# A change to a kernel

A Trainium2 kernel in Tile for eight cores. Each change is traced through the code before it is run; then its result is given, and at the end why.

## The reference

~~~python
import numpy as np
import jax
import jax.numpy as jnp
def _softmax(x, axis=-1):
    return jax.nn.softmax(x, axis=axis)
def _gelu(x):
    return jax.nn.gelu(x, approximate=True)
def _silu(x):
    return jax.nn.silu(x)
def _sigmoid(x):
    return jax.nn.sigmoid(x)
def _layernorm(x, axis=-1, eps=1e-05):
    m = jnp.mean(x, axis=axis, keepdims=True)
    v = jnp.var(x, axis=axis, keepdims=True)
    return (x - m) / jnp.sqrt(v + eps)
def _scatter_add(tgt, idx, src, axis=0):
    return tgt.at[idx].add(src)
def _segment_sum(src, seg, n):
    return jax.ops.segment_sum(src, seg, n)
kernel_name = 'mk_xattn_seq_d1_seqx_r2_59d396'
def setup_float32(seed: int=0):
    np.random.seed(seed)
    _w = jnp.asarray
    def _rec_inputs():
        import jax
        import jax.numpy as jnp
        _rk = jax.random.key(0)
        x = -0.0001548 + 1 * jax.random.normal(jax.random.fold_in(_rk, 1), (16, 100, 640), jnp.float32)
        _lenS = 100 - jax.random.randint(jax.random.fold_in(_rk, 7), (16,), 0, max(1, 100 // 4) + 1, jnp.int32)
        _lenS2 = 722 - jax.random.randint(jax.random.fold_in(_rk, 8), (16,), 0, max(1, 722 // 4) + 1, jnp.int32)
        _ctx_768P = jax.random.normal(jax.random.fold_in(_rk, 11), (16, 16, 384), jnp.float32)
        _ctx_768c = jax.random.dirichlet(jax.random.fold_in(_rk, 511), 0.3 * jnp.ones((16,), jnp.float32), (16, 722))
        _ctx_768t = jnp.einsum('bsk,bkd->bsd', _ctx_768c, _ctx_768P)
        _ctx_768t = _ctx_768t * jax.lax.rsqrt(jnp.mean(jnp.square(_ctx_768t)) + 1e-12) * 0.953939
        ctx_768 = 0.00141353 + 0.998943 * (_ctx_768t + 0.3 * jax.random.normal(jax.random.fold_in(_rk, 611), (16, 722, 384), jnp.float32))
        return (x, ctx_768)
    x, ctx_768 = _rec_inputs()
    def _L0_xattn_setup():
        import jax, jax.numpy as jnp
        import numpy as np
        HEADS = 8
        NUM_TOKENS = 4
        CROSS_ATTENTION_DIM = 384
        def _mha(q, k, v, heads=HEADS):
            B, Sq, H = q.shape
            Sk = k.shape[1]
            d = H // heads
            qh = q.reshape(B, Sq, heads, d).transpose(0, 2, 1, 3)
            kh = k.reshape(B, Sk, heads, d).transpose(0, 2, 1, 3)
            vh = v.reshape(B, Sk, heads, d).transpose(0, 2, 1, 3)
            scores = jnp.einsum('bhqd,bhkd->bhqk', qh, kh) * jnp.asarray(d, q.dtype) ** (-0.5)
            probs = jax.nn.softmax(scores, axis=-1)
            out = jnp.einsum('bhqk,bhkd->bhqd', probs, vh)
            return out.transpose(0, 2, 1, 3).reshape(B, Sq, H)
        key = jax.random.key(0)
        ks = jax.random.split(key, 10)
        B, S, H, CAD, T = (4, 512, 640, CROSS_ATTENTION_DIM, NUM_TOKENS)
        sc = 0.02
        return {'hidden_states': jax.random.normal(ks[0], (B, S, H), jnp.float32), 'encoder_hidden_states': jax.random.normal(ks[1], (B, 77 + T, CAD), jnp.float32), 'Wq': jax.random.normal(ks[2], (H, H), jnp.float32) * sc, 'Wk': jax.random.normal(ks[3], (CAD, H), jnp.float32) * sc, 'Wv': jax.random.normal(ks[4], (CAD, H), jnp.float32) * sc, 'Wq_ca': jax.random.normal(ks[5], (T, H), jnp.float32) * sc, 'Wk_ca': jax.random.normal(ks[6], (CAD, H), jnp.float32) * sc, 'Wv_ca': jax.random.normal(ks[7], (CAD, H), jnp.float32) * sc, 'Wout': jax.random.normal(ks[8], (H, H), jnp.float32) * sc, 'b_out': jnp.zeros((H,), jnp.float32)}
    _L0_xattn_all = _L0_xattn_setup()
    _L0_xattn_in = {k: v for k, v in _L0_xattn_all.items() if k in ('Wq', 'Wk', 'Wv', 'Wq_ca', 'Wk_ca', 'Wv_ca', 'Wout', 'b_out')}
    del _L0_xattn_all
    return {'x': x, 'ctx_768': ctx_768, 'L0_xattn_Wq': _L0_xattn_in['Wq'], 'L0_xattn_Wk': _L0_xattn_in['Wk'], 'L0_xattn_Wv': _L0_xattn_in['Wv'], 'L0_xattn_Wq_ca': _L0_xattn_in['Wq_ca'], 'L0_xattn_Wk_ca': _L0_xattn_in['Wk_ca'], 'L0_xattn_Wv_ca': _L0_xattn_in['Wv_ca'], 'L0_xattn_Wout': _L0_xattn_in['Wout'], 'L0_xattn_b_out': _L0_xattn_in['b_out']}
def reference_float32(x, ctx_768, L0_xattn_Wq, L0_xattn_Wk, L0_xattn_Wv, L0_xattn_Wq_ca, L0_xattn_Wk_ca, L0_xattn_Wv_ca, L0_xattn_Wout, L0_xattn_b_out):
    import jax
    import jax.numpy as jnp
    def _L0_xattn_ref(hidden_states, encoder_hidden_states, Wq, Wk, Wv, Wq_ca, Wk_ca, Wv_ca, Wout, b_out):
        import jax, jax.numpy as jnp
        import numpy as np
        HEADS = 8
        NUM_TOKENS = 4
        CROSS_ATTENTION_DIM = 384
        def _mha(q, k, v, heads=HEADS):
            B, Sq, H = q.shape
            Sk = k.shape[1]
            d = H // heads
            qh = q.reshape(B, Sq, heads, d).transpose(0, 2, 1, 3)
            kh = k.reshape(B, Sk, heads, d).transpose(0, 2, 1, 3)
            vh = v.reshape(B, Sk, heads, d).transpose(0, 2, 1, 3)
            scores = jnp.einsum('bhqd,bhkd->bhqk', qh, kh) * jnp.asarray(d, q.dtype) ** (-0.5)
            probs = jax.nn.softmax(scores, axis=-1)
            out = jnp.einsum('bhqk,bhkd->bhqd', probs, vh)
            return out.transpose(0, 2, 1, 3).reshape(B, Sq, H)
        residual = hidden_states
        unet_size = residual.shape[1]
        end_pos = encoder_hidden_states.shape[1] - NUM_TOKENS
        enc = encoder_hidden_states[:, :end_pos, :]
        ca = encoder_hidden_states[:, end_pos:, :]
        query = hidden_states @ Wq
        keyt = enc @ Wk
        valt = enc @ Wv
        hs = _mha(query, keyt, valt)
        ca_q1 = jnp.einsum('btc,th->bch', ca, Wq_ca)
        indices = np.linspace(0, CROSS_ATTENTION_DIM - 1, unet_size).astype(np.int64)
        ca_q1 = ca_q1[:, indices, :]
        ca_hs1 = _mha(ca_q1, residual, residual)
        ca_q2 = ca_hs1 @ Wq
        ca_k2 = ca @ Wk_ca
        ca_v2 = ca @ Wv_ca
        ca_hs2 = _mha(ca_q2, ca_k2, ca_v2)
        out = hs + ca_hs2
        out = out @ Wout + b_out
        out = out + residual
        return out
    x = _L0_xattn_ref(x, ctx_768, L0_xattn_Wq, L0_xattn_Wk, L0_xattn_Wv, L0_xattn_Wq_ca, L0_xattn_Wk_ca, L0_xattn_Wv_ca, L0_xattn_Wout, L0_xattn_b_out)
    return x
_drawn_inputs = setup_float32
def setup_float32(seed=0):
    import zlib
    import numpy as np
    out = dict(_drawn_inputs(seed))
    spreads = {'L0_xattn_b_out': (0.0, 0.1)}
    factors = {'L0_xattn_Wq': 8.0, 'L0_xattn_Wk': 8.0, 'L0_xattn_Wq_ca': 8.0, 'L0_xattn_Wk_ca': 8.0}
    for name, (base, spread) in spreads.items():
        noise = np.random.default_rng([zlib.crc32(name.encode()), seed]).standard_normal(out[name].shape)
        drawn = base * np.exp(spread * noise) if base else spread * noise
        out[name] = jnp.asarray(drawn.astype(out[name].dtype))
    for name, factor in factors.items():
        out[name] = (out[name] * factor).astype(out[name].dtype)
    return out
def setup_inputs():
    return {k: jnp.asarray(v).astype(jnp.bfloat16) for k, v in setup_float32(0).items()}
def reference(**inputs):
    out = reference_float32(**{k: v.astype(jnp.float32) for k, v in inputs.items()})
    return jax.tree.map(lambda v: v.astype(jnp.bfloat16), out)
~~~

## The kernel

This version passes the check below.

~~~python
import numpy as np
import ml_dtypes
import concourse.bass as bass
from concourse import mybir
from concourse.bass_isa import ReduceOp
from concourse.libnrt import get_dma_mask_from_physical, logical_to_physical_core_id
from concourse.libnrt import PhysicalAddress
F32 = mybir.dt.float32
BF16 = mybir.dt.bfloat16
ACT = mybir.ActivationFunctionType
ALU = mybir.AluOpType
AX = mybir.AxisListType
ENG = mybir.EngineType
B = 2
S = 100
H = 640
C = 384
NH = 8
D = 80
NK = 718
NT = 4
KT = 6
KOFF = [0, 128, 256, 384, 512, 590]
SCALE = float(D) ** -0.5
PIECES = []
for _j in range(5):
    for _h in range(NH):
        lo, hi = max(128 * _j, D * _h), min(128 * _j + 128, D * _h + D)
        if lo < hi:
            PIECES.append((_j, _h))
NP = len(PIECES)
def input_shard_spec():
    chip = ("core_a", "core_b", "hbm")
    return {"x": (chip, None, None), "ctx_768": (chip, None, None)}
def _masks():
    p = np.arange(128)
    mq = np.zeros((128, NP), np.float32)
    for i, (j, h) in enumerate(PIECES):
        mq[(128 * j + p) // D == h, i] = SCALE
    mh = np.zeros((128, 5, NH), np.float32)
    for j in range(5):
        for h in range(NH):
            mh[(128 * j + p) // D == h, j, h] = 1.0
    b, r, h, t = p // 64, (p // 32) % 2, (p // 4) % 8, p % 4
    mr = np.zeros((128, B, NH), np.float32)
    mv = np.zeros((128, NH), np.float32)
    for hh in range(NH):
        for bb in range(B):
            mr[(b == bb) & (r == 0) & (h == hh), bb, hh] = SCALE
        mv[h == hh, hh] = 1.0
    tail = (p >= 50).astype(np.float32).reshape(128, 1)
    return np.concatenate(
        [mq, mh.reshape(128, -1), mr.reshape(128, -1), mv, tail], axis=1
    ).astype(np.float32)
def _sel():
    idx = np.linspace(0, C - 1, S).astype(np.int64)
    s = np.zeros((C, S), np.float32)
    s[idx, np.arange(S)] = 1.0
    return s.reshape(3, 128, S).transpose(1, 0, 2).reshape(128, 3 * S)
def kernel(tc, ins, outs):
    nc = tc.nc
    x, ctx = ins["x"], ins["ctx_768"]
    out = outs[0]
    cst16 = np.concatenate([np.eye(128, dtype=np.float32), _sel()], axis=1)
    cst16_d = nc.inline_tensor(cst16.astype(ml_dtypes.bfloat16), name="cst16")
    cst32_d = nc.inline_tensor(_masks(), name="cst32")
    NM = NP + 40 + 16 + 8 + 1
    with (
        tc.tile_pool(name="w", bufs=1) as wp,
        tc.tile_pool(name="wk", bufs=2) as kp,
        tc.psum_pool(name="ps", bufs=2) as pp,
    ):
        def persist(shape, dtype, name):
            return wp.tile(shape, dtype, name=name)
        ctxn = [persist([128, KT, C], BF16, f"ctxn{b}") for b in range(B)]
        cst = persist([128, 128 + 3 * S], BF16, "cst")
        msk = persist([128, NM], F32, "msk")
        wk = persist([128, 3, H], BF16, "wk")
        wv = persist([128, 3, H], BF16, "wv")
        wq = persist([128, 5, H], BF16, "wq")
        wo = persist([128, 5, H], BF16, "wo")
        wkca = persist([128, 3, H], BF16, "wkca")
        wvca = persist([128, 3, H], BF16, "wvca")
        wqca = persist([128, H], BF16, "wqca")
        xna = persist([S, B, H], BF16, "xna")
        xn = [xna[:, b, :] for b in range(B)]
        carep = persist([128, C], BF16, "carep")
        xa = [persist([S, NH, D + 1], BF16, f"xa{b}") for b in range(B)]
        bias = persist([S, H], BF16, "bias")
        ident = cst[:, 0:128]
        def sel(c):
            return cst[:, 128 + c * S : 128 + (c + 1) * S]
        o = 0
        mq = msk[:, o : o + NP]
        o += NP
        mh = msk[:, o : o + 40].rearrange("p (j h) -> p j h", j=5)
        o += 40
        mr = msk[:, o : o + 16].rearrange("p (b h) -> p b h", b=B)
        o += 16
        mv = msk[:, o : o + 8]
        o += 8
        mtail = msk[:, o : o + 1]
        def load_ctx(b, eng):
            eng.dma_start(
                out=ctxn[b][:, 0:5, :],
                in_=ctx[b, 0:640, :].rearrange("(t p) c -> p t c", p=128),
            )
            eng.dma_start(out=ctxn[b][0:82, 5, :], in_=ctx[b, 640:722, :])
        def load_w(t, name, eng):
            eng.dma_start(out=t[:], in_=ins[name][:, :].rearrange("(k p) n -> p k n", p=128))
        junk = persist([128, 512], BF16, "junk")
        nc.vector.memset(junk[:], 0.0)
        nc.vector.memset(wqca[:], 0.0)
        nc.scalar.dma_start(out=cst[:, 0:128], in_=cst16_d[:, 0:128])
        load_ctx(0, nc.sync)
        load_w(wk, "L0_xattn_Wk", nc.sync)
        nc.scalar.dma_start(out=xna[:], in_=x[:, :, :].rearrange("b s h -> s b h"))
        nc.scalar.dma_start(out=msk[:], in_=cst32_d[:, :])
        load_w(wq, "L0_xattn_Wq", nc.sync)
        for b in range(B):
            nc.scalar.dma_start(
                out=carep[b * 64 : b * 64 + 64, :],
                in_=ctx[b, NK : NK + NT, :].unsqueeze(0).to_broadcast([16, NT, C]),
            )
        nc.scalar.dma_start(out=wqca[0:NT, :], in_=ins["L0_xattn_Wq_ca"][:, :])
        nc.sync.dma_start(
            out=bias[:], in_=ins["L0_xattn_b_out"][:].unsqueeze(0).to_broadcast([S, H])
        )
        nc.sync.dma_start(out=cst[:, 128:], in_=cst16_d[:, 128:])
        load_w(wv, "L0_xattn_Wv", nc.sync)
        load_ctx(1, nc.sync)
        load_w(wkca, "L0_xattn_Wk_ca", nc.sync)
        load_w(wvca, "L0_xattn_Wv_ca", nc.sync)
        load_w(wo, "L0_xattn_Wout", nc.sync)
        ctxT = [persist([128, 3, NK + NT], BF16, f"ctxT{b}") for b in range(B)]
        kT = [persist([128, 5, NK], BF16, f"kT{b}") for b in range(B)]
        vv = [persist([128, KT, NH, D + 1], BF16, f"vv{b}") for b in range(B)]
        xT = persist([128, 5, B * S], BF16, "xT")
        qm = persist([128, NP, B, S], BF16, "qm")
        pT = [
            [persist([128, KT, 128], BF16, f"pT{b}_{h}") for h in range(NH)]
            for b in range(B)
        ]
        p1T = [persist([S, NH, 128], BF16, f"p1T{b}") for b in range(B)]
        xb = [persist([S, H], F32, f"xb{b}") for b in range(B)]
        p2c = [persist([S, 128], BF16, f"p2c{b}") for b in range(B)]
        p2T = [persist([128, S], BF16, f"p2T{b}") for b in range(B)]
        recv = [persist([S, 7, H], BF16, f"recv{b}") for b in range(B)]
        res = [persist([S, H], BF16, f"res{b}") for b in range(B)]
        for b in range(B):
            for h in range(NH):
                nc.vector.memset(pT[b][h][:, :, S:128], 0.0)
            nc.gpsimd.memset(p1T[b][:, :, S:128], 0.0)
            nc.gpsimd.memset(p2c[b][:], 0.0)
            nc.gpsimd.memset(vv[b][:, 0:5, :, D : D + 1], 1.0)
            nc.gpsimd.memset(xa[b][:, :, D : D + 1], 1.0)
        nc.gpsimd.memset(recv[0][:].rearrange("p b c -> p (b c)").bitcast(F32), 0.0)
        nc.vector.memset(recv[1][:].rearrange("p b c -> p (b c)").bitcast(F32), 0.0)
        for b in range(B):
            nc.gpsimd.tensor_copy(
                vv[b][:, 5, :, D : D + 1], mtail.unsqueeze(1).to_broadcast([128, NH, 1])
            )
            nc.gpsimd.tensor_copy(
                xa[b][:, :, 0:D], xn[b].rearrange("p (h d) -> p h d", h=NH)
            )
        def g_tile(dtype=F32):
            return pp.tile(
                [128, 512 if dtype == F32 else 1024], dtype, name="g", tag="g", bufs=4
            )
        def s_tile():
            return pp.tile([128, 2, 512], F32, name="s", tag="s", bufs=2)
        def copy(eng, o_, i_):
            if eng is nc.scalar:
                nc.scalar.copy(o_, i_)
            else:
                nc.vector.tensor_copy(o_, i_)
        mm = nc.tensor.matmul
        def st_ctxT(b, c, eng):
            ps = g_tile(BF16)
            for t in range(KT):
                n = 128 if t < 5 else 82
                nc.tensor.transpose(
                    ps[:, t * 128 : t * 128 + n],
                    ctxn[b][0:n, t, c * 128 : c * 128 + 128],
                    ident[0:n, 0:n],
                )
            copy(eng, ctxT[b][:, c, :], ps[:, 0 : NK + NT])
        def st_k(b, j, *engs):
            for half in range(2):
                ps = g_tile()
                for c in range(3):
                    mm(
                        ps[:, 0:359],
                        wk[:, c, j * 128 : j * 128 + 128],
                        ctxT[b][:, c, half * 359 : half * 359 + 359],
                        start=(c == 0),
                        stop=(c == 2),
                    )
                copy(engs[half], kT[b][:, j, half * 359 : half * 359 + 359], ps[:, 0:359])
        def st_v(b, t, *engs):
            for half in range(2):
                ps = g_tile()
                eng = engs[half]
                for c in range(3):
                    mm(
                        ps[:, 0:320],
                        ctxT[b][:, c, KOFF[t] : KOFF[t] + 128],
                        wv[:, c, half * 320 : half * 320 + 320],
                        start=(c == 0),
                        stop=(c == 2),
                    )
                o_ = vv[b][:, t, half * 4 : half * 4 + 4, 0:D]
                i_ = ps[:, 0:320].rearrange("p (h d) -> p h d", h=4)
                if t < 5:
                    copy(eng, o_, i_)
                elif eng is nc.scalar:
                    nc.scalar.activation(o_, i_, ACT.Copy, scale=mtail)
                else:
                    nc.vector.tensor_scalar(o_, i_, mtail, None, ALU.mult)
        def st_xT():
            ps = g_tile(BF16)
            for b in range(B):
                for k in range(5):
                    nc.tensor.transpose(
                        ps[:, k * 200 + b * S : k * 200 + b * S + S],
                        xn[b][:, k * 128 : k * 128 + 128],
                        ident[0:S, 0:S],
                    )
            copy(nc.vector, xT[:].rearrange("p k n -> p (k n)"), ps[:, 0:1000])
        def st_q(j):
            ps = g_tile()
            for k in range(5):
                mm(
                    ps[:, 0:200],
                    wq[:, k, j * 128 : j * 128 + 128],
                    xT[:, k, :],
                    start=(k == 0),
                    stop=(k == 4),
                )
            idx = [i for i, (jj, _) in enumerate(PIECES) if jj == j]
            p0, n = idx[0], len(idx)
            nc.vector.tensor_tensor(
                qm[:, p0 : p0 + n, :, :].rearrange("p n b q -> p n (b q)"),
                ps[:, 0:200].unsqueeze(1).to_broadcast([128, n, 200]),
                mq[:, p0 : p0 + n].unsqueeze(2).to_broadcast([128, n, 200]),
                ALU.mult,
            )
        pend = {}
        def st_s(b, h):
            ps = s_tile()
            pcs = [(i, j) for i, (j, hh) in enumerate(PIECES) if hh == h]
            for t in range(KT):
                for n, (i, j) in enumerate(pcs):
                    mm(
                        ps[:, t // 3, (t % 3) * S : (t % 3) * S + S],
                        kT[b][:, j, KOFF[t] : KOFF[t] + 128],
                        qm[:, i, b, :],
                        start=(n == 0),
                        stop=(n == len(pcs) - 1),
                    )
            mx = kp.tile([128, S], F32, name="mx", bufs=3)
            nc.vector.tensor_reduce(
                mx[:],
                ps[:, :, 0:300].rearrange("p a (t q) -> p q a t", t=3),
                AX.XY,
                ALU.max,
            )
            gx = kp.tile([128, S], F32, name="gx", bufs=3)
            nc.gpsimd.partition_all_reduce(gx[:], mx[:], 128, ReduceOp.max)
            pend[(b, h)] = (ps, gx)
        def st_e(b, h):
            ps, gx = pend.pop((b, h))
            sd = kp.tile([128, KT, S], F32, name="sd", bufs=3)
            nc.vector.tensor_tensor(
                sd[:].rearrange("p (a t) q -> p a t q", a=2),
                ps[:, :, 0:300].rearrange("p a (t q) -> p a t q", t=3),
                gx[:].unsqueeze(1).unsqueeze(1).to_broadcast([128, 2, 3, S]),
                ALU.subtract,
            )
            nc.scalar.activation(pT[b][h][:, :, 0:S], sd[:], ACT.Exp)
        hs = [None] * B
        hsT = [None] * B
        def st_pv(b, heads):
            ps = g_tile()
            if heads[0] == 0:
                hs[b] = kp.tile([S, H], BF16, name="hs")
            for i, h in enumerate(heads):
                for t in range(KT):
                    mm(
                        ps[:, i * 81 : i * 81 + 81],
                        pT[b][h][:, t, :],
                        vv[b][:, t, h, :],
                        start=(t == 0),
                        stop=(t == KT - 1),
                    )
            norm(ps, hs[b][:, heads[0] * D : (heads[-1] + 1) * D], len(heads))
        def norm(ps, dst, n):
            o4 = ps[0:S, 0 : n * 81].rearrange("p (h d) -> p h d", h=n)
            ri = kp.tile([S, n, 1], F32, name=f"ri{n}")
            nc.vector.reciprocal(ri[:], o4[:, :, D : D + 1])
            nc.vector.tensor_tensor(
                dst.rearrange("p (h d) -> p h d", h=n),
                o4[:, :, 0:D],
                ri[:].to_broadcast([S, n, D]),
                ALU.mult,
            )
        def st_hsT(b, js, eng):
            ps = g_tile()
            if js[0] == 0:
                hsT[b] = kp.tile([128, 5, S], BF16, name="hsT")
            n = len(js)
            for i, j in enumerate(js):
                mm(
                    ps[:, i * S : i * S + S],
                    hs[b][:, j * 128 : j * 128 + 128],
                    ident[0:S, 0:S],
                    start=True,
                    stop=False,
                )
                mm(
                    ps[:, i * S : i * S + S],
                    v2bd[:, j * 128 : j * 128 + 128],
                    p2T[b][:],
                    start=False,
                    stop=True,
                )
            copy(
                eng,
                hsT[b][:, js[0] : js[0] + n, :].rearrange("p j q -> p (j q)"),
                ps[:, 0 : n * S],
            )
        wps = {}
        def st_wo(b, half, js):
            if js[0] == 0:
                wps[(b, half)] = g_tile()
            ps2 = wps[(b, half)]
            hf = slice(half * 320, half * 320 + 320)
            for j in js:
                mm(
                    ps2[0:S, 0:320],
                    hsT[b][:, j, :],
                    wo[:, j, hf],
                    start=(j == 0),
                    stop=(j == 4),
                )
            if js[-1] == 4:
                nc.vector.tensor_tensor(
                    res[b][:, hf], ps2[0:S, 0:320], xb[b][:, hf], ALU.add
                )
        caT = persist([128, 3, 128], BF16, "caT")
        wbd = persist([128, 5, 4, NH, NT], BF16, "wbd")
        caG = [persist([128, NH, S], BF16, f"caG{b}") for b in range(B)]
        zz_l = persist([128, S], BF16, "zz_l")
        p1 = [None] * B
        hh1 = [None] * B
        k2bd = [persist([128, 5, NH, NT], BF16, f"k2bd{b}") for b in range(B)]
        v2bd = persist([128, H], BF16, "v2bd")
        hs1T = persist([128, 5, B * S], BF16, "hs1T")
        q2T = persist([128, 5, B * S], BF16, "q2T")
        def ca_T():
            psx = g_tile(BF16)
            for c in range(3):
                nc.tensor.transpose(
                    psx[:, c * 128 : c * 128 + 128], carep[:, c * 128 : c * 128 + 128], ident
                )
            copy(nc.scalar, caT[:].rearrange("p c n -> p (c n)"), psx[:, 0:384])
        def ca_w():
            ps = g_tile()
            for j in range(5):
                mm(
                    ps[:, j * NT : j * NT + NT],
                    wqca[:, j * 128 : j * 128 + 128],
                    ident[:, 0:NT],
                    start=True,
                    stop=True,
                )
            for r in range(4):
                nc.vector.tensor_tensor(
                    wbd[:, :, r, :, :],
                    ps[:, 0:20].rearrange("p (j t) -> p j t", j=5).unsqueeze(2).to_broadcast([128, 5, NH, NT]),
                    mh.unsqueeze(3).to_broadcast([128, 5, NH, NT]),
                    ALU.mult,
                )
        def ca_g():
            ps = g_tile()
            for c in range(3):
                mm(ps[:, 0:S], caT[:, c, :], sel(c), start=(c == 0), stop=(c == 2))
            copy(nc.scalar, zz_l[:], ps[:, 0:S])
        def ca_z():
            ps = g_tile()
            for j in range(5):
                mm(
                    ps[:, 0:200],
                    wbd[:, j, :, :, :].rearrange("p r h t -> p (r h t)"),
                    xT[:, j, :],
                    start=(j == 0),
                    stop=(j == 4),
                )
            for b in range(B):
                nc.vector.tensor_tensor(
                    caG[b][:],
                    ps[:, b * S : b * S + S].unsqueeze(1).to_broadcast([128, NH, S]),
                    mr[:, b, :].unsqueeze(2).to_broadcast([128, NH, S]),
                    ALU.mult,
                )
        def st_xb():
            for b in range(B):
                nc.vector.tensor_tensor(xb[b][:], xn[b], bias[:], ALU.add)
        def warm(n):
            ps = g_tile()
            for _ in range(n):
                mm(ps[:], junk[:, 0:128], junk[:], start=True, stop=True)
        def ca_kv():
            ps = g_tile()
            for j in range(5):
                for c in range(3):
                    mm(
                        ps[:, j * 8 : j * 8 + 8],
                        wkca[:, c, j * 128 : j * 128 + 128],
                        caT[:, c, :].rearrange("p (b g t) -> p b g t", b=B, g=16)[:, :, 0, :],
                        start=(c == 0),
                        stop=(c == 2),
                    )
            for b in range(B):
                nc.vector.tensor_tensor(
                    k2bd[b][:],
                    ps[:, 0:40].rearrange("p (j b t) -> p j b t", j=5, b=B)[:, :, b, :].unsqueeze(2).to_broadcast([128, 5, NH, NT]),
                    mh.unsqueeze(3).to_broadcast([128, 5, NH, NT]),
                    ALU.mult,
                )
            for half in range(2):
                ps = g_tile()
                for c in range(3):
                    mm(
                        ps[:, 0:320],
                        caT[:, c, :],
                        wvca[:, c, half * 320 : half * 320 + 320],
                        start=(c == 0),
                        stop=(c == 2),
                    )
                nc.vector.tensor_tensor(
                    v2bd[:, half * 320 : half * 320 + 320].rearrange("p (h d) -> p h d", h=4),
                    ps[:, 0:320].rearrange("p (h d) -> p h d", h=4),
                    mv[:, half * 4 : half * 4 + 4].unsqueeze(2).to_broadcast([128, 4, D]),
                    ALU.mult,
                )
        def ca_s1(b):
            p1[b] = kp.tile([S, NH, S], BF16, name="p1")
            for half in range(2):
                ps = g_tile()
                mm(
                    ps[0:S, 0:400],
                    zz_l[:],
                    caG[b][:, half * 4 : half * 4 + 4, :].rearrange("p h q -> p (h q)"),
                    start=True,
                    stop=True,
                )
                v = ps[0:S, 0:400].rearrange("p (h k) -> p h k", h=4)
                m1 = kp.tile([S, 4], F32, name="m1")
                nc.vector.tensor_reduce(m1[:], v, AX.X, ALU.max)
                d1 = kp.tile([S, 4, S], F32, name="d1")
                nc.vector.tensor_tensor(
                    d1[:], v, m1[:].unsqueeze(2).to_broadcast([S, 4, S]), ALU.subtract
                )
                nc.scalar.activation(p1[b][:, half * 4 : half * 4 + 4, :], d1[:], ACT.Exp)
        def ca_p1T(b):
            ps = g_tile(BF16)
            for h in range(NH):
                nc.tensor.transpose(ps[0:S, h * S : h * S + S], p1[b][:, h, :], ident[0:S, 0:S])
            copy(
                nc.scalar,
                p1T[b][:, :, 0:S],
                ps[0:S, 0:800].rearrange("p (h q) -> p h q", h=NH),
            )
        def ca_hs1(b):
            hh1[b] = kp.tile([S, H], BF16, name="h1")
            for half in range(2):
                ps = g_tile()
                for hh in range(4):
                    h = half * 4 + hh
                    mm(
                        ps[:, hh * 81 : hh * 81 + 81],
                        p1T[b][:, h, :],
                        xa[b][:, h, :],
                        start=True,
                        stop=True,
                    )
                norm(ps, hh1[b][:, half * 320 : half * 320 + 320], 4)
        def ca_hs1T(b):
            h1 = hh1[b]
            ps2 = g_tile(BF16)
            for k in range(5):
                nc.tensor.transpose(
                    ps2[:, k * S : k * S + S], h1[:, k * 128 : k * 128 + 128], ident[0:S, 0:S]
                )
            copy(
                nc.scalar,
                hs1T[:, :, b * S : b * S + S],
                ps2[:, 0:500].rearrange("p (k q) -> p k q", k=5),
            )
        def ca_q2(j):
            ps = g_tile()
            for k in range(5):
                mm(
                    ps[:, 0:200],
                    wq[:, k, j * 128 : j * 128 + 128],
                    hs1T[:, k, :],
                    start=(k == 0),
                    stop=(k == 4),
                )
            nc.scalar.mul(q2T[:, j, :], ps[:, 0:200], SCALE)
        def ca_s2():
            ps = g_tile()
            for b in range(B):
                for j in range(5):
                    mm(
                        ps[0:S, b * 32 : b * 32 + 32],
                        q2T[:, j, b * S : b * S + S],
                        k2bd[b][:, j, :, :].rearrange("p h t -> p (h t)"),
                        start=(j == 0),
                        stop=(j == 4),
                    )
            v = ps[0:S, 0:64].rearrange("p (g t) -> p g t", t=NT)
            m2 = kp.tile([S, 16], F32, name="m2")
            nc.vector.tensor_reduce(m2[:], v, AX.X, ALU.max)
            e2 = kp.tile([S, 16, NT], F32, name="e2")
            nc.vector.tensor_tensor(
                e2[:], v, m2[:].unsqueeze(2).to_broadcast([S, 16, NT]), ALU.subtract
            )
            nc.scalar.activation(e2[:], e2[:], ACT.Exp)
            l2 = kp.tile([S, 16], F32, name="l2")
            nc.vector.tensor_reduce(l2[:], e2[:], AX.X, ALU.add)
            r2 = kp.tile([S, 16], F32, name="r2")
            nc.vector.reciprocal(r2[:], l2[:])
            for b in range(B):
                nc.vector.tensor_tensor(
                    p2c[b][:, b * 64 : b * 64 + 32].rearrange("p (g t) -> p g t", t=NT),
                    e2[:, b * 8 : b * 8 + 8, :],
                    r2[:, b * 8 : b * 8 + 8].unsqueeze(2).to_broadcast([S, 8, NT]),
                    ALU.mult,
                )
        def ca_p2T():
            ps2 = g_tile(BF16)
            for b in range(B):
                nc.tensor.transpose(ps2[:, b * S : b * S + S], p2c[b][:], ident[0:S, 0:S])
            for b in range(B):
                copy(nc.scalar, p2T[b][:], ps2[:, b * S : b * S + S])
        groups = [list(range(8))]
        def send(cc, b):
            sem = cc.sems[b]
            for arm in tc.SwitchCoreId([ENG.Pool], n=512):
                rank = arm.logical % 8
                base = arm.logical - rank
                def phys(r):
                    return logical_to_physical_core_id(base + r, arm.node_id_4)
                root = PhysicalAddress.from_phys(phys(0), node_id=arm.node_id_4)
                if rank != 0:
                    cc.remote_dma(
                        recv[b][:, rank - 1, :],
                        res[b][:],
                        remote_sem=sem,
                        pid=root.pnc,
                        routing_id=arm.pa.rid,
                        dma_engine_mask=get_dma_mask_from_physical(arm.pa.phys, phys(0)),
                    )
                else:
                    total = sum(
                        get_dma_mask_from_physical(phys(r), phys(0)).bit_count()
                        for r in range(1, 8)
                    )
                    cc.wait_entry_barrier(synchronizes=[recv[0][:], recv[1][:]])
                    cc.wait_inc(sem, total, acquire=[recv[b][:]])
            nc.sync.dma_start(
                out=out[2:16, :, :].rearrange("(r b) q n -> b q r n", b=B)[b],
                in_=recv[b][:],
            )
        V, A = nc.vector, nc.scalar
        with tc.collective(replica_groups=groups, shared_outs=[recv[0][:], recv[1][:]], sems=2) as cc:
            with tc.manual_schedule(engines={ENG.PE, ENG.DVE, ENG.Activation, ENG.Pool}):
                warm(16)
                st_ctxT(0, 0, A)
                st_ctxT(0, 1, V)
                st_ctxT(0, 2, A)
                st_k(0, 0, A, V)
                st_xT()
                st_k(0, 1, A, V)
                st_k(0, 2, A, V)
                st_q(0)
                st_q(1)
                ca_T()
                ca_w()
                st_s(0, 0)
                st_q(2)
                st_xb()
                st_k(0, 3, A, A)
                ca_g()
                st_e(0, 0)
                st_s(0, 1)
                st_q(3)
                st_v(0, 0, A, A)
                st_e(0, 1)
                st_s(0, 2)
                st_k(0, 4, A, A)
                st_q(4)
                st_e(0, 2)
                st_s(0, 3)
                st_v(0, 1, A, A)
                st_v(0, 2, A, V)
                st_e(0, 3)
                st_s(0, 4)
                st_v(0, 3, A, A)
                st_ctxT(1, 0, V)
                st_e(0, 4)
                st_s(0, 5)
                st_ctxT(1, 1, A)
                st_ctxT(1, 2, V)
                st_v(0, 4, A, A)
                st_e(0, 5)
                st_s(0, 6)
                st_k(1, 0, A, A)
                st_v(0, 5, A, V)
                st_e(0, 6)
                st_s(0, 7)
                st_k(1, 1, A, A)
                ca_z()
                st_e(0, 7)
                st_s(1, 0)
                st_k(1, 2, A, A)
                ca_s1(0)
                st_e(1, 0)
                st_s(1, 1)
                st_k(1, 3, A, A)
                ca_s1(1)
                st_e(1, 1)
                st_s(1, 2)
                ca_p1T(0)
                st_k(1, 4, A, A)
                st_e(1, 2)
                st_s(1, 3)
                ca_hs1(0)
                ca_p1T(1)
                st_pv(0, (0, 1, 2, 3, 4))
                st_e(1, 3)
                st_s(1, 4)
                ca_hs1T(0)
                ca_hs1(1)
                st_pv(0, (5, 6, 7))
                st_e(1, 4)
                st_s(1, 5)
                st_v(1, 0, A, A)
                ca_hs1T(1)
                ca_kv()
                st_e(1, 5)
                st_s(1, 6)
                ca_q2(0)
                ca_q2(1)
                st_v(1, 1, A, A)
                ca_q2(2)
                ca_q2(3)
                st_e(1, 6)
                st_s(1, 7)
                ca_q2(4)
                st_v(1, 2, A, A)
                ca_s2()
                st_v(1, 3, A, A)
                st_e(1, 7)
                ca_p2T()
                st_v(1, 4, A, V)
                st_hsT(0, (0, 1, 2), A)
                st_hsT(0, (3, 4), A)
                st_v(1, 5, A, V)
                st_wo(0, 0, range(5))
                st_wo(0, 1, range(5))
                st_pv(1, (0, 1, 2, 3, 4))
                st_pv(1, (5, 6, 7))
                st_hsT(1, (0, 1, 2), A)
                st_wo(1, 0, (0, 1, 2))
                st_wo(1, 1, (0, 1, 2))
                st_hsT(1, (3, 4), A)
                st_wo(1, 0, (3, 4))
                st_wo(1, 1, (3, 4))
            for b in range(B):
                nc.scalar.dma_start(out=out[b, :, :], in_=res[b][:])
            send(cc, 0)
            send(cc, 1)
~~~

## The check

Each version is built for the chip and then run in the instruction-level simulator with its race detector on. The run must end, and the outputs must be finite and agree with the reference within bounds. A version can fail by a data race, a semaphore race, a deadlock, NaN or inf, wrong values, a read of memory that it has not written, or a refusal by the build. The simulator fills memory that was never written with NaN and refuses most reads of bytes that still belong to an earlier tile. Tile gives a tile its slot at its first write; tiles of one tag take their slots in the order in which the code first writes them, while other ready work may be reordered; a deadlock over slots is found when the kernel is built.

## Change 1, to the kernel above

~~~diff
--- before.py
+++ after.py
@@ -457,12 +457,14 @@
                 )
                 v = ps[0:S, 0:400].rearrange("p (h k) -> p h k", h=4)
                 m1 = kp.tile([S, 4], F32, name="m1")
-                nc.vector.tensor_reduce(m1[:], v, AX.X, ALU.max)
-                d1 = kp.tile([S, 4, S], F32, name="d1")
-                nc.vector.tensor_tensor(
-                    d1[:], v, m1[:].unsqueeze(2).to_broadcast([S, 4, S]), ALU.subtract
-                )
-                nc.scalar.activation(p1[b][:, half * 4 : half * 4 + 4, :], d1[:], ACT.Exp)
+                nc.vector.tensor_reduce(m1[:], v, AX.X, ALU.max, negate=True)
+                for hh in range(4):
+                    nc.scalar.activation(
+                        p1[b][:, half * 4 + hh, :],
+                        v[:, hh, :],
+                        ACT.Exp,
+                        bias=m1[:, hh : hh + 1],
+                    )
         def ca_p1T(b):
             ps = g_tile(BF16)
             for h in range(NH):
@@ -570,6 +572,7 @@
                     )
                     cc.wait_entry_barrier(synchronizes=[recv[0][:], recv[1][:]])
                     cc.wait_inc(sem, total, acquire=[recv[b][:]])
+            nc.scalar.dma_start(out=out[b, :, :], in_=res[b][:])
             nc.sync.dma_start(
                 out=out[2:16, :, :].rearrange("(r b) q n -> b q r n", b=B)[b],
                 in_=recv[b][:],
@@ -591,7 +594,6 @@
                 ca_w()
                 st_s(0, 0)
                 st_q(2)
-                st_xb()
                 st_k(0, 3, A, A)
                 ca_g()
                 st_e(0, 0)
@@ -605,71 +607,72 @@
                 st_e(0, 2)
                 st_s(0, 3)
                 st_v(0, 1, A, A)
-                st_v(0, 2, A, V)
+                st_v(0, 2, A, A)
                 st_e(0, 3)
                 st_s(0, 4)
                 st_v(0, 3, A, A)
                 st_ctxT(1, 0, V)
                 st_e(0, 4)
                 st_s(0, 5)
-                st_ctxT(1, 1, A)
+                ca_z()
+                st_v(0, 4, A, A)
+                st_ctxT(1, 1, V)
                 st_ctxT(1, 2, V)
-                st_v(0, 4, A, A)
                 st_e(0, 5)
                 st_s(0, 6)
                 st_k(1, 0, A, A)
                 st_v(0, 5, A, V)
                 st_e(0, 6)
                 st_s(0, 7)
+                ca_s1(0)
                 st_k(1, 1, A, A)
-                ca_z()
                 st_e(0, 7)
                 st_s(1, 0)
                 st_k(1, 2, A, A)
-                ca_s1(0)
+                ca_p1T(0)
                 st_e(1, 0)
                 st_s(1, 1)
+                ca_s1(1)
                 st_k(1, 3, A, A)
-                ca_s1(1)
                 st_e(1, 1)
                 st_s(1, 2)
-                ca_p1T(0)
+                ca_hs1(0)
                 st_k(1, 4, A, A)
+                st_xb()
                 st_e(1, 2)
                 st_s(1, 3)
-                ca_hs1(0)
                 ca_p1T(1)
                 st_pv(0, (0, 1, 2, 3, 4))
+                ca_hs1T(0)
                 st_e(1, 3)
                 st_s(1, 4)
-                ca_hs1T(0)
                 ca_hs1(1)
                 st_pv(0, (5, 6, 7))
+                st_v(1, 0, A, A)
                 st_e(1, 4)
                 st_s(1, 5)
-                st_v(1, 0, A, A)
                 ca_hs1T(1)
+                st_v(1, 1, A, A)
                 ca_kv()
                 st_e(1, 5)
                 st_s(1, 6)
                 ca_q2(0)
                 ca_q2(1)
-                st_v(1, 1, A, A)
                 ca_q2(2)
                 ca_q2(3)
+                ca_q2(4)
                 st_e(1, 6)
                 st_s(1, 7)
-                ca_q2(4)
+                ca_s2()
                 st_v(1, 2, A, A)
-                ca_s2()
-                st_v(1, 3, A, A)
                 st_e(1, 7)
                 ca_p2T()
+                st_v(1, 3, A, A)
+                st_hsT(0, (0, 1, 2), V)
+                st_hsT(0, (3, 4), A)
                 st_v(1, 4, A, V)
-                st_hsT(0, (0, 1, 2), A)
-                st_hsT(0, (3, 4), A)
+                st_wo(0, 0, range(5))
                 st_v(1, 5, A, V)
-                st_wo(0, 0, range(5))
                 st_wo(0, 1, range(5))
                 st_pv(1, (0, 1, 2, 3, 4))
                 st_pv(1, (5, 6, 7))
@@ -679,7 +682,5 @@
                 st_hsT(1, (3, 4), A)
                 st_wo(1, 0, (3, 4))
                 st_wo(1, 1, (3, 4))
-            for b in range(B):
-                nc.scalar.dma_start(out=out[b, :, :], in_=res[b][:])
             send(cc, 0)
             send(cc, 1)
~~~

### Trace

1. The hunks in diff order.
 - `ca_s1`: the reduce gains `negate=True`. `d1` and its subtract go. Four `activation` calls read PSUM `v[:, hh, :]` with `bias=m1[:, hh : hh + 1]` and write `p1[b]` slices. Tags touched: `m1`, `d1`, `p1`, `g`.
 - `send`: the `out[b]` store from `res[b]` now sits inside it, on the scalar queue, after the core switch.
 - Schedule: `st_xb` moves from after `st_q(2)` to after `st_k(1, 4)`. `ca_z`, both `ca_s1`, both `ca_p1T`, `ca_hs1(0)`, `ca_hs1T(0)`, `ca_q2(4)` and several `st_v` move. The copy engine changes for `st_v(0, 2)`, `st_ctxT(1, 1)` and `st_hsT(0, (0, 1, 2))`.
 - Tail: the loop of two `out[b]` stores before the sends is removed.

2. Is the new softmax arithmetic right? For half 0, `v` is `[100, 4, 100]` over columns 0 to 399 of one bank, and `m1` is `[100, 4]` F32. The old path formed v − m, then Exp. The new one writes −m and computes func(scale·in + bias), which the Trainium skill's ScalarE page gives as the instruction's formula, with bias allowed as a per-partition pointer. With scale left at its default, as in the old call, this is exp(v − m). At hh = 0 the input is columns 0:100, at hh = 2 columns 200:300, at hh = 3 columns 300:400. Outputs are `p1[b][:, half * 4 + hh, :]`: heads 0..3 for half 0 and 4..7 for half 1. All eight heads are written before `ca_p1T` reads `p1[b][:, h, :]`. The value dimension of `m1` matches head hh on both sides.

3. Are the operands legal? ScalarE reads fp32 PSUM at byte offsets 0, 400, 800 and 1200, each a multiple of 4. The bias is SBUF F32 `[100, 1]`, on the same partitions 0 to 99 as the input. The output is bf16 in SBUF, so the narrow PSUM write rule is not involved. `negate` on the reduce is a keyword whose builder signature is not printed; nothing shown contradicts it. If it negates the result, the value is −max, as the new bias needs. This remains a small uncertainty.

4. Can VectorE and ScalarE collide in the bank? The reduce reads the whole 400 columns, then ScalarE reads the same bank and quadrants. Each of the four activations takes `m1`, which that reduce writes, so a semaphore orders them. No VectorE read of this tile follows, since the subtract is gone. Half 1 uses another `g` slot, one bank each. The collision question ends with the `m1` dependency.

5. Do the `m1` slots rotate safely? Pool `wk` has two buffers, and there are four `m1` tiles: b0h0, b0h1, b1h0, b1h1. The third takes the first's slot; its last readers are now the four ScalarE calls of b0h0, all earlier in program order. `p1` has two buffers and two tiles, first written by ScalarE. Removing `d1` frees 2 × 1600 bytes per partition, so space shrinks.

6. Could the new order deadlock over `g` or `s`? `g` has four slots, `s` two of two banks: 4 + 4 = 8 banks. A cycle needs a tile whose release comes after the first write of the tile that reuses its slot. Every helper but `st_wo` finishes its `g` tile within itself. At the end: `st_hsT(1, (0, 1, 2))` slot a, `wps[(1, 0)]` b, `wps[(1, 1)]` c, `st_hsT(1, (3, 4))` d. Four slots serve, and nothing allocates further before b and c close. `st_wo(0, 0, range(5))`, then `st_v(1, 5)`, then `st_wo(0, 1)` each close at once. Score tiles: `st_e(b, h)` always precedes the next `st_s`, so no more than one is pending there. `ca_s1(0)` between `st_s(0, 7)` and `st_e(0, 7)` takes only `g`. Program order itself therefore satisfies every wait.

7. Does any moved call read before its producer?
 - `ca_z` needs `wbd` from `ca_w` and `xT` from `st_xT`, both far earlier; it writes `caG`, first read in `ca_s1(0)` after `st_s(0, 7)`. `zz_l` comes from `ca_g`, before `st_e(0, 0)`.
 - For batch 0 the chain runs `ca_s1(0)`, `ca_p1T(0)`, `ca_hs1(0)`, `ca_hs1T(0)`; for batch 1 `ca_s1(1)`, `ca_p1T(1)`, `ca_hs1(1)`, `ca_hs1T(1)`. All are in order, before `ca_q2(0)`.
 - `ca_q2(0)` to `(4)` precede `ca_s2`; `ca_kv` precedes both; `ca_p2T` precedes `st_hsT(0, ...)`.
 - `st_ctxT(1, 0..2)` all precede `st_k(1, 0)`. Head 1 of batch 1 spans rows 80 to 159, so j = 0 and 1: `st_k(1, 1)` is before `st_s(1, 0)`. Head 4 needs j = 2, 3, ready before `st_s(1, 2)`. Head 6 needs j = 4, written before `st_s(1, 3)`.
 - `st_v(0, 0..5)` are done before `st_s(0, 7)`, ahead of `st_pv(0, ...)`. `st_v(1, 0..5)` are done before `st_pv(1, ...)`.
 - `st_xb` writes `xb` before `st_wo(0, 0)` reads it.
 No read is left ahead of its write.

8. Do the engine swaps hurt? `st_ctxT(1, 1, V)` and `st_hsT(0, (0, 1, 2), V)` are `tensor_copy` from PSUM to bf16 SBUF, legal for VectorE. `st_v(0, 2, A, A)` has t = 2, a plain ScalarE copy. Destinations are unchanged.

9. Does the moved store race? It reads `res[b]`, fully written by `st_wo(b, 0)` and `st_wo(b, 1)`; the remote DMA only reads `res[b]` too. Its target `out[b]` is rows 0 and 1, disjoint from `out[2:16]` for both b. Nothing later rewrites `res`. The switch names only `ENG.Pool`, so the store's queue is outside it. Should coverage of `out` be tracked coarsely, `out[1]` would only follow the earlier store of `recv[0]`; no remote sender waits on that store, so no cycle forms. The semaphores `cc.sems[0]` and `[1]` and their totals are untouched.

10. Weighing: no fault follows from the lines. The riskiest new access is ScalarE reading the score bank just after VectorE, closed by `bias=m1[:, hh : hh + 1]`. The remaining doubts are the unprinted meaning of `negate` and the store's place inside the collective. The forecast is a pass.

Verdict before the run: it passes the check (chance of passing: 88 in 100).

### Result

The version passed the check.

## Why change 1 passed

A near version gave wrong values:

~~~text
AssertionError: relative error 3.520896e-01 > 2e-2
assert 0.3520896014498916 < 0.02
~~~

From that version to this one:

~~~diff
--- before.py
+++ after.py
@@ -573,4 +573,5 @@
                     cc.wait_entry_barrier(synchronizes=[recv[0][:], recv[1][:]])
                     cc.wait_inc(sem, total, acquire=[recv[b][:]])
+            nc.scalar.dma_start(out=out[b, :, :], in_=res[b][:])
             nc.sync.dma_start(
                 out=out[2:16, :, :].rearrange("(r b) q n -> b q r n", b=B)[b],
~~~

The change could most easily have broken where it deletes the tail loop `for b in range(B):` with `nc.scalar.dma_start(out=out[b, :, :], in_=res[b][:])`. Those two stores are the only writers of `out[0]` and `out[1]`: the other store covers `out[2:16, :, :]` alone. The line that keeps the kernel right is the same store put back inside `send`, which runs as `send(cc, 0)` and `send(cc, 1)`, so both batches are written once each.

The near version lacks exactly that line, and the diff from it to this version is that one addition. Its message is `relative error 3.520896e-01 > 2e-2`. Leaving 2 of 16 batches out, an eighth of the output, would give a relative error of about the square root of 2/16, 0.3536, in a norm-type measure if those rows held zeros. The printed 0.3521 lies close to that. The zeros are likely, not shown: the message names no rows. This rule comes from the code; the message fits it.

`res[b]` is complete by then, since both halves of `st_wo` write it earlier, and the remote DMA only reads it. The new `ca_s1` path holds because each activation reads `bias=m1[:, hh : hh + 1]`, which the negated reduce writes.

On a chip. No chip run of this version is shown, and a pass in the simulator leaves that open.

The trace in hindsight. The forecast was right. Step 9 decided it: it found the moved store, its source and its disjoint target. It did not say that these stores are the sole writers of `out[0]` and `out[1]`, which is what the near version shows.

Step 6 holds: every helper but `st_wo` finishes its `g` tile within itself, and one `s` tile is pending between `st_s` and its `st_e`. Step 1 is false in one item: it says that "both `ca_p1T`" move, but `ca_p1T(1)` is an unchanged line of the diff and only `ca_p1T(0)` moves. The verdict does not rest on that item.

The result settles the doubts on `negate` in step 3 and on the store's place in step 9. Both rested partly on unprinted builder behaviour.

To carry over. When a change moves an output store from a tail loop into a helper, list every output row and name the one remaining line that writes it, counting the helper's calls.
